# A change to a kernel

A Trainium2 kernel in raw Bass. Each change is traced through the code before it is run; then its result is given, and at the end why.

## The inputs

From the reference program:

~~~python
kernel_name = 'mk_seq_postln_d2_jaxref_r8_99eb1a'
~~~

The reference program's inputs, by name, type and shape:

~~~text
L0_attn_x: float32 [2, 1024, 128]
L0_attn_Wq: float32 [512, 128]
L0_attn_Wk: float32 [512, 128]
L0_attn_Wv: float32 [1024, 128]
L0_attn_Wg: float32 [1024, 128]
L0_attn_Wo: float32 [128, 1024]
L0_attn_gn_weight: float32 [1024]
L0_attn_gn_bias: float32 [1024]
L0_ffn_norm1_w: float32 [128]
L0_ffn_norm2_w: float32 [128]
L0_ffn_Wq: float32 [128, 128]
L0_ffn_Wdkv: float32 [64, 128]
L0_ffn_Wuk: float32 [128, 64]
L0_ffn_Wuv: float32 [128, 64]
L0_ffn_Wo: float32 [128, 128]
L0_ffn_ln_g: float32 [64]
L0_ffn_ln_b: float32 [64]
L0_ffn_gate_w: float32 [4, 128]
L0_ffn_gate_b: float32 [4]
L0_ffn_W1: float32 [4, 512, 128]
L0_ffn_b1: float32 [4, 512]
L0_ffn_W2: float32 [4, 128, 512]
L0_ffn_b2: float32 [4, 128]
L1_attn_Wq: float32 [128, 128]
L1_attn_bq: float32 [128]
L1_attn_Wk: float32 [128, 128]
L1_attn_bk: float32 [128]
L1_attn_Wv: float32 [128, 128]
L1_attn_bv: float32 [128]
L1_attn_Wo: float32 [128, 128]
L1_ffn_weight: float32 [128, 128]
~~~

## The kernel

This version passes the check below. Parts that the changes do not touch are left out, as marked.

~~~python
from contextlib import ExitStack
from itertools import accumulate
import concourse.bass as bass
from concourse import mybir
import numpy as np
F32 = mybir.dt.float32
BF16 = mybir.dt.bfloat16
I32 = mybir.dt.int32
U32 = mybir.dt.uint32
ALU = mybir.AluOpType
ACT = mybir.ActivationFunctionType
AX = mybir.AxisListType
P = 128
B, T = 2, 1024
NT = T // P
NTILE = B * NT
RH, RD, RV = 8, 64, 128
AH, AD = 16, 8
HG = 4
NG = AH // HG
NS = 3
VROWS, VW = 32, AD + 1
KV = 64
NE, HID = 4, 512
EM = HID // P
PARTS = 3
HALF = 64
Q_OF, K_OF = (0, 0, 0, 1, 1, 1, 2), (0, 1, 2, 0, 1, 2, 0)
NPROD = len(Q_OF)
SROWS = NPROD * AD
MROWS = SROWS + PARTS
EROWS = MROWS + 2
RSQRT_SEED = float(0x5F3759DF)
MASKED = -1e30
NEG = -1e9
QSCALE = AD ** -0.5
C = 512
QT = C // P
MAXIMA = HG * QT
O_LAG, N_LAG, Y_LAG = 2, 4, 6
SORTED = NT + NE - 1
W1S = 4
PROBS = 3
def as_bf16(a):
    u = np.ascontiguousarray(a, dtype=np.float32).view(np.uint32)
    half = ((u + 0x7FFF + ((u >> 16) & 1)) >> 16).astype(np.uint16)
    return np.ascontiguousarray(half).view(np.float32)
def constants():
# ... lines 49 to 77 left out
    c["c_kcos"] = np.tile(cos8, (AH, 1)).astype(f)
    c["c_ksin"] = np.tile(sin8, (AH, 1)).astype(f)
# ... lines 80 to 106 left out
def swap_halves(w):
    return w.reshape(AH, 2, AD // 2, -1)[:, ::-1].reshape(AH * AD, -1)
# ... lines 109 to 143 left out
class Arena:
    def __init__(self, tensor, words):
        self.tensor, self.words, self.at, self.most = tensor, words, 0, 0
    def tile(self, *shape, dtype=F32, rows=P):
# ... lines 148 to 153 left out
        if dtype != F32:
            a = a.bitcast(dtype)
        if len(shape) == 1:
            return a
        names = " ".join("abcde"[:len(shape)])
        sizes = {k: s for k, s in zip("abcde", shape)}
        return a.rearrange(f"p ({names}) -> p {names}", **sizes)
def build(nc, d, out, phases=5):
    ctx = ExitStack()
    with ctx:
        words = 52000
        A = Arena(ctx.enter_context(nc.sbuf_tensor("arena", [P, words], F32)), words)
        PS = ctx.enter_context(nc.psum_tensor("banks", [P, 8, 512], F32))
        def sem(name):
            return ctx.enter_context(nc.semaphore(name))
        def bank(b):
            return PS[:, b, :]
        def pair(q):
            return PS[:, 2 * q:2 * q + 2, :].rearrange("p b n -> p (b n)")
        q_dram = nc.dram_tensor("q_products", [2, B, P, NPROD, T], BF16, kind="Internal").ap()
        k_dram = nc.dram_tensor("k_products", [2, B, P, NPROD, T], BF16, kind="Internal").ap()
        xs_dram = [nc.dram_tensor(f"sorted_rows_{b}", [SORTED * P, P + 1], F32, kind="Internal").ap() for b in range(B)]
        ys_dram = [nc.dram_tensor(f"expert_rows_{b}", [T + SORTED * P, P], F32, kind="Internal").ap() for b in range(B)]
        X = A.tile(NTILE, P)
        ident = A.tile(P)
        masks = A.tile(12, P, dtype=BF16)
        identb = masks[:, 9, :]
        stats = A.tile(NTILE, 6)
        mv = A.tile(NTILE, 2)
        newt = A.tile(2, 16)
        rstd = A.tile(16)
        epst = A.tile(2)
        sq = A.tile(P)
        xss, xrr, shift = A.tile(NTILE), A.tile(NTILE), A.tile(NTILE)
        U = A.tile(NTILE, P)
        common_end = A.at
        wqk, wv, wg = A.tile(2 * RH * RD), A.tile(RH * RV), A.tile(RH * RV)
        wo = A.tile(RH, P)
        gn = A.tile(2, RH)
        decay, gchunk = A.tile(RH * P), A.tile(4 * P)
        rcos, rsin = A.tile(NT, RD // 2), A.tile(NT, RD // 2)
        gq, gk = A.tile(RH), A.tile(RH)
        stacks_at = A.at
        XT = A.tile(NTILE, P)
        rc, rs = A.tile(2 * RH * RD), A.tile(2 * RH * RD)
        rot = [A.tile(2 * RH * RD) for _ in range(2)]
        outputs_at = A.at
        qd = [A.tile(RH * RD) for _ in range(2)]
        kd = [A.tile(RH * RD) for _ in range(2)]
        qkT = A.tile(8, P)
        vv = [A.tile(RH, P) for _ in range(2)]
        sm = A.tile(RH, P)
        state = [A.tile(4 * P) for _ in range(2)]
        stdec = A.tile(4 * P)
        oc = [A.tile(RH, P) for _ in range(2)]
        wmean, gvar, grs, gnt = A.tile(RH), A.tile(RH), A.tile(RH), A.tile(2, RH)
        osq = A.tile(RH, P)
        on = A.tile(RH, P)
        sig = A.tile(RH, P)
        ga = A.tile(RH, P)
        uu = A.tile(RH, P)
        retention_end = A.at
        V = A.tile(B, NT, AH, VW)
        mx = [A.tile(2, MAXIMA) for _ in range(2)]
        nm1, nm2 = A.tile(P, rows=MAXIMA), A.tile(P, rows=MAXIMA)
        nmp = [A.tile(PARTS, P, dtype=BF16, rows=MAXIMA) for _ in range(2)]
        pick_at = A.at
        kq = [[A.tile(C) for _ in range(2)] for _ in range(2)]
        hn_at = A.at
        rem = [[A.tile(C) for _ in range(2)] for _ in range(2)]
        parts = [[A.tile(PARTS, C, dtype=BF16) for _ in range(2)] for _ in range(2)]
        lst, lmv = A.tile(QT, 6), [A.tile(QT, 2) for _ in range(2)]
        lvar, lrs, ltmp = ([A.tile(QT) for _ in range(2)] for _ in range(3))
        latent_at = A.at
        wq2, wuk2 = A.tile(2, P), A.tile(2, P, rows=KV)
        wdkv, wuv = A.tile(KV), A.tile(P, rows=KV)
        norms, lnp = A.tile(2), A.tile(2, rows=KV)
        latent_end = A.at
        wout, token, bqs = A.tile(P), A.tile(NT), A.tile(1)
        table_at = A.at
        tab_cos, tab_sin = A.tile(T), A.tile(T)
        group_at = A.at
        hn_, hT = [A.tile(QT, P) for _ in range(2)], [A.tile(C) for _ in range(2)]
        lat, latT = [A.tile(QT, KV) for _ in range(2)], [A.tile(C, rows=KV) for _ in range(2)]
        raw = [[A.tile(C) for _ in range(2)] for _ in range(2)]
        group_end = A.at
        A.at = common_end
        Pr = [A.tile(HG, C) for _ in range(PROBS)]
        assert A.at <= stacks_at
        A.at = stacks_at
        slots = [(A.tile(2, 2, C, dtype=BF16), A.tile(2, T, dtype=BF16)) for _ in range(NS)]
        Qs, Ks = zip(*slots[1:], slots[0])
        assert A.at <= outputs_at
        A.at = outputs_at
        tw, twp, twn = A.tile(P), A.tile(P), A.tile(P)
        tsum, tsc, thalf = A.tile(1), A.tile(1), A.tile(1)
        ones = A.tile(P)
        t_xT = A.tile(NTILE, P)
        osb = A.tile(2, 512)
        rden = A.tile(NT // 2, HG)
        On = A.tile(NT, P)
        OT = A.tile(T)
        h2T, yg = A.tile(T), A.tile(NT, P)
        b2, w2 = A.tile(NE * P), A.tile(NE * EM, P)
        assert A.at <= retention_end
        A.at = table_at
        w1 = [A.tile(HID) for _ in range(W1S)]
        assert A.at <= group_at
        A.at = group_at
        xs, hsT, hid = A.tile(SORTED, P + 1), A.tile(SORTED * P), [A.tile(HID) for _ in range(2)]
        hn = A.tile(NT, P + 1)
        assert A.at <= group_end
        A.at = latent_at
        wqkv, bqk, bv = A.tile(3, P), A.tile(2), A.tile(P)
        gate, enorm = A.tile(NE), A.tile(2)
        assert A.at <= latent_end
        A.at = pick_at
        b1, gateb, steps = A.tile(NE * EM), A.tile(NE), A.tile(NT + SORTED + 1)
        logit, hot, top, left = A.tile(NT, NE), A.tile(NT, NE), A.tile(NT), A.tile(NT)
        hotb = A.tile(NT + 1, NE, dtype=BF16)
        rank, over, need, start = A.tile(NT, NE), A.tile(NE, NT), A.tile(NE), A.tile(NE)
        slot_f, slot_i = A.tile(NT), A.tile(NT, dtype=U32)
        past, whose = A.tile(SORTED + 1, NE - 1), A.tile(SORTED + 1)
        A.at += -A.at % 4
        whose_i = A.tile(2, SORTED + 1, dtype=I32)
        b1_of, pick1 = A.tile(SORTED + 1, EM), A.tile(SORTED + 1, EM)
        assert A.at <= hn_at
        hT1 = [OT[:, c * C:(c + 1) * C] for c in range(2)]
        load = {k: sem("load_" + k) for k in ("x_first", "wqk", "x", "qk", "rest", "gv", "wo", "mask")}
        dve_step, pool_step, act_step = sem("dve_step"), sem("pool_step"), sem("act_step")
        xT_done, xT_copied = sem("xT_done"), sem("xT_copied")
        qk_done, rot_muls, rot_ready = sem("qk_done"), sem("rot_muls"), sem("rot_ready")
        k_rotated, k_first, idle_ready = sem("k_rotated"), sem("k_first"), sem("idle_ready")
        v_done, v_copied = sem("v_done"), sem("v_copied")
# ... lines 288 to 292 left out
        o_rstd, o_normed = sem("o_rstd"), sem("o_normed")
        g_done, g_silu = sem("g_done"), sem("g_silu")
        onT_done, onT_affine, u_ready = sem("onT_done"), sem("onT_affine"), sem("u_ready")
        y_done, y_added = sem("y_done"), sem("y_added")
        ln_rstd, ln_done = sem("ln_rstd"), sem("ln_done")
        stored = sem("stored")
# ... lines 299 to 303 left out
        lat_statted, lat_rooted, lat_ready = sem("lat_statted"), sem("lat_rooted"), sem("lat_ready")
        use_full, use_emptied = sem("bank7_full"), sem("bank7_emptied")
        part_stored = [[sem(f"{w}_parts_stored_{c}") for c in range(2)] for w in "qk"]
        PART_DMAS = (3, 3)
# ... lines 308 to 310 left out
        def chain(eng, s):
            def link(ins):
                counts[s.name] = counts.get(s.name, 0) + 1
                ins.then_inc(s, 1)
                eng.wait_ge(s, counts[s.name])
            return link
        def rsqrt(eng, link, y, v, tmp):
            link(eng.tensor_scalar(y.bitcast(I32), v.bitcast(I32), -0.5, RSQRT_SEED, ALU.mult, ALU.add))
            for k in range(3):
                link(eng.scalar_tensor_tensor(out=tmp, in0=y, scalar=-0.5, in1=y, op0=ALU.mult, op1=ALU.mult))
                link(eng.tensor_tensor(tmp, tmp, v, ALU.mult))
                ins = eng.scalar_tensor_tensor(out=y, in0=tmp, scalar=1.5, in1=y, op0=ALU.add, op1=ALU.mult)
                if k < 2:
                    link(ins)
            return ins
        def root_of(eng, link, y, v, tmp):
            link(eng.tensor_tensor(y, v, epst[:, 1:2].to_broadcast(list(v.shape)), ALU.pow))
            link(eng.tensor_tensor(tmp, y, y, ALU.mult))
            link(eng.tensor_tensor(tmp, tmp, v, ALU.mult))
            link(eng.tensor_scalar(tmp, tmp, -0.5, 1.5, ALU.mult, ALU.add))
            return eng.tensor_tensor(y, y, tmp, ALU.mult)
        def heads(a, n=RH):
            return a.rearrange("p (h v) -> p h v", h=n)
        def spread(a, n, w):
            return a.unsqueeze(2).to_broadcast([P, n, w])
        def statistics(v_, link, lo, hi):
            for i in range(lo, hi):
                ins = v_.bn_stats(stats[:, i, :], X[:, i, :])
            link(ins)
            for i in range(lo, hi):
                ins = v_.bn_aggr(mv[:, i, :], stats[:, i, :])
            link(ins)
        def parted(eng, kind, m):
            if m >= 0:
                eng.wait_ge(pj[kind], m + 1)
        def ready(e, s, n):
            if n >= 1:
                e.wait_ge(s, n)
        def stored_wait(eng, w, i):
            if i >= 2:
                eng.wait_ge(part_stored[w][i % 2], 16 * PART_DMAS[w] * (i // 2))
        def first_of(m):
            return NT - 1 + QT * m
        USES = {(first_of(m) + i // 2, i % 2): (kind, m) for m in range(2)
                for i, kind in enumerate("T A Q S L K KS V".split())}
        USE = {at: i for i, at in enumerate(sorted(USES))}
        def norm1_rooted(link, m):
            g_ = nc.gpsimd
            t = slice(QT * m, QT * (m + 1))
            link(g_.tensor_tensor(xss[:, t], newt[:, 1, t], newt[:, 1, t], ALU.mult))
            link(g_.tensor_tensor(xss[:, t], xss[:, t], mv[:, t, 1], ALU.mult))
            link(g_.tensor_scalar(xss[:, t], xss[:, t], 1e-6, None, ALU.add))
            return root_of(g_, link, xrr[:, t], xss[:, t], newt[:, 0, t])
        def norm1_scaled(m):
            for i in range(QT * m, QT * (m + 1)):
                ins = nc.vector.tensor_scalar(X[:, i, :], X[:, i, :], mv[:, i, 0:1], newt[:, 1, i:i + 1],
                                              ALU.subtract, ALU.mult)
            return ins
        def norm1_made(m):
            for i in range(QT * m, QT * (m + 1)):
                ins = nc.scalar.activation(hn_[m % 2][:, i % QT, :], X[:, i, :], ACT.Copy, scale=xrr[:, i:i + 1])
            return ins
        def latents_rooted(link, m):
            g_, c = nc.gpsimd, m % 2
            link(g_.tensor_scalar(lvar[c], lmv[c][:, :, 1], 1e-5, None, ALU.add))
            return root_of(g_, link, lrs[c], lvar[c], ltmp[c])
        def rotated(link, w, m):
            g_ = nc.gpsimd
            cols = slice(m % 2 * C, (m % 2 + 1) * C)
            link(g_.tensor_tensor(raw[w][0], raw[w][0], tab_cos[:, cols], ALU.mult))
            link(g_.tensor_tensor(raw[w][1], raw[w][1], tab_sin[:, cols], ALU.mult))
            return g_.tensor_tensor(kq[w][m % 2], raw[w][0], raw[w][1], ALU.add)
        def latents_statted(link, m):
            v_, c = nc.vector, m % 2
            for t in range(QT):
                ins = v_.bn_stats(lst[:, t, :], lat[c][:, t, :])
            link(ins)
            for t in range(QT):
                ins = v_.bn_aggr(lmv[c][:, t, :], lst[:, t, :])
            return ins
        def latents_scaled(m):
            c = m % 2
            for t in range(QT):
                ins = nc.vector.tensor_scalar(lat[c][:, t, :], lat[c][:, t, :], lmv[c][:, t, 0:1], lrs[c][:, t:t + 1],
                                              ALU.subtract, ALU.mult)
            return ins
        def gate_product(pe, i):
            for s in range(RH):
                ins = nc.tensor.matmul(bank(s // 4)[:, (s % 4) * P:(s % 4 + 1) * P],
                                       wg[:, s * P:(s + 1) * P], XT[:, i, :], start=True, stop=True)
            ins.then_inc(g_done, 1)
        def project_out(pe, i):
            pe.wait_ge(u_ready, i + 1)
            ready(pe, y_added, i)
            ready(pe, use_emptied, sum(at <= (i + 2, 1) for at in USES))
            for s in range(RH):
                ins = nc.tensor.matmul(bank(7)[:, 0:P], uu[:, s, :], wo[:, s, :],
                                       start=(s == 0), stop=(s == RH - 1))
            ins.then_inc(y_done, 1)
        def turn_normed(pe, i):
            pe.wait_ge(o_normed, i + 1)
            pe.wait_ge(sc_masked, min(i + 2, NTILE))
            for s in range(RH):
                ins = nc.tensor.transpose(bank(4 + s // 4)[:, (s % 4) * P:(s % 4 + 1) * P], on[:, s, :], ident)
            ins.then_inc(onT_done, 1)
        def keep_output(act, i):
            act.wait_ge(o_done, i + 1)
            ready(act, o_normed, i - 1)
            nc.scalar.activation(oc[i % 2].rearrange("p s t -> p (s t)"), pair(1), ACT.Copy).then_inc(o_kept, 1)
            act.wait_ge(o_kept, i + 1)
            ready(act, var_summed, i)
            nc.scalar.activation(osq, oc[i % 2], ACT.Square).then_inc(o_squared, 1)
        def affine(act, i):
            act.wait_ge(onT_done, i + 1)
            ready(act, u_ready, i)
            for s in range(RH):
                ins = nc.scalar.activation(ga[:, s, :], bank(4 + s // 4)[:, (s % 4) * P:(s % 4 + 1) * P],
                                           ACT.Identity, scale=gn[:, 0, s:s + 1], bias=gn[:, 1, s:s + 1])
            ins.then_inc(onT_affine, 1)
        def open_gate(act, i):
            act.wait_ge(g_done, i + 1)
            ready(act, u_ready, i)
            nc.scalar.activation(sig.rearrange("p s t -> p (s t)"), pair(0), ACT.Silu).then_inc(g_silu, 1)
        def sum_squares(dve, i):
            dve.wait_ge(o_squared, i + 1)
            ready(dve, o_rstd, i)
            nc.vector.tensor_reduce(gvar, osq, AX.X, ALU.add).then_inc(var_summed, 1)
        def gated(dve, i):
            dve.wait_ge(onT_affine, i + 1)
            dve.wait_ge(g_silu, i + 1)
            ready(dve, y_done, i)
            nc.vector.tensor_tensor(uu, ga, sig, ALU.mult).then_inc(u_ready, 1)
        def normalise(dve, i):
            dve.wait_ge(o_rstd, i + 1)
            ready(dve, onT_done, i)
            nc.vector.tensor_tensor(on, oc[i % 2], spread(grs, RH, P), ALU.mult).then_inc(o_normed, 1)
        def add_output(dve, link, i):
            v_ = nc.vector
            dve.wait_ge(y_done, i + 1)
            v_.tensor_tensor(X[:, i, :], bank(7)[:, 0:P], X[:, i, :], ALU.add).then_inc(y_added, 1)
            dve.wait_ge(y_added, i + 1)
            link(v_.bn_stats(stats[:, i, :], X[:, i, :]))
            link(v_.bn_aggr(mv[:, i, :], stats[:, i, :]))
        def group_root(pool, link, i):
            g_ = nc.gpsimd
            pool.wait_ge(var_summed, i + 1)
            link(g_.tensor_scalar(gvar, gvar, 1.0 / RV, 1e-5, ALU.mult, ALU.add))
            ready(pool, o_normed, i)
            root_of(g_, link, grs, gvar, gnt[:, 0, :]).then_inc(o_rstd, 1)
        def part0(w, m):
            return nc.scalar.activation(parts[w][m % 2][:, 0, :], kq[w][m % 2], ACT.Copy)
        def remainder(e_, w, m):
            return e_.tensor_tensor(rem[w][m % 2], kq[w][m % 2], parts[w][m % 2][:, 0, :], ALU.subtract)
        def part1(w, m):
            return nc.scalar.activation(parts[w][m % 2][:, 1, :], rem[w][m % 2], ACT.Copy)
        def part2(e_, w, m):
            return e_.tensor_tensor(parts[w][m % 2][:, 2, :], rem[w][m % 2], parts[w][m % 2][:, 1, :], ALU.subtract)
        block = ctx.enter_context(nc.Block())
        @block.sync
        def _(sp):
            sp.dma_start(ident, d["c_ident"]).then_inc(load["x_first"], 16)
            x_in = d["x"].rearrange("(n p) d -> p n d", p=P)
            sp.dma_start(X[:, 0:4, :], x_in[:, 0:4, :]).then_inc(load["x_first"], 16)
            sp.dma_start(wqk, d["r_wqk"]).then_inc(load["wqk"], 16)
            sp.dma_start(rcos, d["c_rcos"]).then_inc(load["qk"], 16)
            sp.dma_start(rsin, d["c_rsin"]).then_inc(load["qk"], 16)
            sp.dma_start(gq, d["c_gq"]).then_inc(load["qk"], 16)
            sp.dma_start(gk, d["c_gk"]).then_inc(load["qk"], 16)
            sp.dma_start(X[:, 4:, :], x_in[:, 4:, :]).then_inc(load["x"], 16)
            sp.dma_start(wv, d["r_wv"]).then_inc(load["gv"], 16)
            sp.dma_start(wg, d["r_wg"]).then_inc(load["gv"], 16)
            sp.dma_start(decay, d["c_decay"].rearrange("p s t -> p (s t)")).then_inc(load["rest"], 16)
            sp.dma_start(gchunk, d["c_gchunk"].rearrange("p s t -> p (s t)")).then_inc(load["rest"], 16)
            sp.dma_start(wo, d["r_wo"]).then_inc(load["wo"], 16)
            sp.dma_start(gn, d["r_gn"]).then_inc(load["wo"], 16)
            sp.dma_start(masks.rearrange("p m q -> p (m q)").bitcast(F32), d["c_mask"].rearrange("p m q -> p (m q)")) \
              .then_inc(load["mask"], 16)
            for t, name in ((tab_cos, "c_kcos"), (tab_sin, "c_ksin"), (wq2, "k_wq"), (wdkv, "k_wdkv"),
                            (wuk2, "k_wuk"), (wuv, "k_wuv"), (wout, "k_wo"), (norms, "k_norm"), (lnp, "k_ln"),
# ... lines 490 to 494 left out
        def _(pe):
            def turn_x(q):
                for k in range(4):
                    i = 4 * q + k
                    ins = nc.tensor.transpose(bank(2 + q)[:, k * P:(k + 1) * P], X[:, i, :], ident)
                ins.then_inc(xT_done, 1)
            def use_bank7(n, slot):
                if (n, slot) not in USES:
                    return
                kind, m = USES[n, slot]
                i, c, bk = USE[n, slot], m % 2, bank(7)
                if i == 0:
                    pe.wait_ge(load2, 160)
                pe.wait_ge(qkT_copied, n + 1)
                ready(pe, use_emptied, i)
                if kind == "T":
                    pe.wait_ge(n1_made, m + 1)
                    for t in range(QT):
                        ins = nc.tensor.transpose(bk[:, t * P:(t + 1) * P], hn_[c][:, t, :], ident)
                elif kind == "A":
                    for t in range(QT):
                        ins = nc.tensor.matmul(bk[:, t * KV:(t + 1) * KV], hT[c][:, t * P:(t + 1) * P], wdkv,
                                               start=True, stop=True)
                elif kind in ("Q", "S"):
                    ins = nc.tensor.matmul(bk, wq2[:, "QS".index(kind), :], hT[c], start=True, stop=True)
                elif kind == "L":
                    pe.wait_ge(lat_ready, m + 1)
                    for t in range(QT):
                        ins = nc.tensor.transpose(bk[0:KV, t * P:(t + 1) * P], lat[c][:, t, :], ident)
                elif kind in ("K", "KS"):
                    ins = nc.tensor.matmul(bk, wuk2[:, ("K", "KS").index(kind), :], latT[c], start=True, stop=True)
                else:
                    for t in range(QT):
                        ins = nc.tensor.matmul(bk[:, t * P:(t + 1) * P], latT[c][:, t * P:(t + 1) * P], wuv,
                                               start=True, stop=True)
                ins.then_inc(use_full, 1)
            def project_qk(n):
                for c in range(2):
                    ins = nc.tensor.matmul(bank(c), XT[:, n, :], wqk[:, c * 512:(c + 1) * 512], start=True, stop=True)
                ins.then_inc(qk_done, 1)
            def idle(n):
                for _ in range(n):
                    nc.tensor.matmul(bank(7)[:, 0:P], uu[:, 0, :], uu[:, 1, :], start=True, stop=True)
            pe.wait_ge(idle_ready, 1)
            idle(6)
            pe.wait_ge(load["x_first"], 32)
            turn_x(0)
            idle(2)
            pe.wait_ge(load["wqk"], 16)
            pe.wait_ge(xT_copied, 1)
            for n in range(-1, NTILE):
                this = 0 <= n < NTILE
                first, last = n % NT == 0, n % NT == NT - 1
                if n == 0:
                    idle(6)
                    pe.wait_ge(rot_muls, 1)
                    project_qk(1)
                    pe.wait_ge(k_rotated, 1)
                if this:
                    pe.wait_ge(rot_ready, n + 1)
                    ready(pe, y_added, n - 2)
                    ready(pe, state_ready, n)
                    for p4 in range(4):
                        nc.tensor.transpose(bank(6)[:, p4 * P:(p4 + 1) * P], qd[n % 2][:, p4 * P:(p4 + 1) * P], ident)
                    for p4 in range(4):
                        ins = nc.tensor.transpose(bank(7)[:, p4 * P:(p4 + 1) * P],
                                                  rot[n % 2][:, 512 + p4 * P:512 + (p4 + 1) * P], ident)
                    ins.then_inc(qkT_done, 1)
                if n + 1 < NTILE and n != 0:
                    ready(pe, g_silu, n - 1)
                    project_qk(n + 1)
                if n == -1:
                    pe.wait_ge(load["x"], 16)
                    for q in range(1, 4):
                        turn_x(q)
                    pe.wait_ge(xT_copied, 4)
                if this:
                    if n == 0:
                        pe.wait_ge(wv_centred, 1)
                    ready(pe, o_kept, n)
# ... lines 575 to 577 left out
                    ins.then_inc(v_done, 1)
                    use_bank7(n, 0)
                    pe.wait_ge(qkT_copied, n + 1)
                    ready(pe, onT_affine, n - 1)
# ... lines 582 to 587 left out
                    pe.wait_ge(v_copied, n + 1)
                    ready(pe, state_ready, n)
                    if not first:
                        for p4 in range(4):
                            for par in range(2):
                                rows = slice(par * RD, (par + 1) * RD)
                                nc.tensor.matmul(bank(2 + par)[:, p4 * P:(p4 + 1) * P], qkT[rows, p4, :],
                                                 state[(n - 1) % 2][rows, p4 * P:(p4 + 1) * P],
                                                 start=(p4 == 0), stop=False, skip_group_check=True)
                i = n - 1
                if 0 <= i < NTILE:
                    if n == 1:
                        pe.wait_ge(load["gv"], 32)
                    if n + 1 < NTILE:
                        pe.wait_ge(rot_muls, n + 2)
                    else:
                        pe.wait_ge(g_silu, i)
                    gate_product(pe, i)
                use_bank7(n, 1)
                if this:
                    if last:
                        nc.tensor.matmul(bank(6)[:, 0:P], ident, ident, start=True, stop=True).then_inc(delta_done, 1)
                    else:
                        if n == 0:
                            pe.wait_ge(k_first, 1)
                        for p4 in range(4):
                            for par in range(2):
                                ins = nc.tensor.matmul(
                                    PS[par * RD:(par + 1) * RD, 6, p4 * P:(p4 + 1) * P],
                                    kd[n % 2][:, (2 * p4 + par) * RD:(2 * p4 + par + 1) * RD],
                                    vv[n % 2][:, 4 * par + p4, :], start=True, stop=True)
                        ins.then_inc(delta_done, 1)
                if this:
                    pe.wait_ge(sc_masked, n + 1)
                    for s in range(RH):
                        ins = nc.tensor.matmul(bank(2 + s // 4)[:, (s % 4) * P:(s % 4 + 1) * P], sm[:, s, :],
                                               vv[n % 2][:, s, :], start=first, stop=True, skip_group_check=not first)
                    ins.then_inc(o_done, 1)
                if n >= 1:
                    turn_normed(pe, n - 1)
                if n >= 2:
                    project_out(pe, n - 2)
        @block.vector
        def _(dve):
            v_ = nc.vector
            link = chain(dve, dve_step)
            dve.wait_ge(load["qk"], 64)
            for n in range(-1, NTILE):
                this = 0 <= n < NTILE
                if n >= 1:
                    sum_squares(dve, n - 1)
                if n + 1 < NTILE:
# ... lines 640 to 648 left out
                    v_.scalar_tensor_tensor(out=rs4[:, :, 0, :], in0=qk4[:, :, 1, :], scalar=-1.0, in1=sinb,
                                            op0=ALU.mult, op1=ALU.mult)
                    v_.tensor_tensor(rs4[:, :, 1, :], qk4[:, :, 0, :], sinb, ALU.mult).then_inc(rot_muls, 1)
                    dve.wait_ge(rot_muls, n + 2)
                    ready(dve, qkT_done, n)
                    v_.tensor_tensor(rot[(n + 1) % 2][:, 512:1024], rc[:, 512:1024], rs[:, 512:1024],
                                     ALU.add).then_inc(k_rotated, 1)
                if n == -1:
                    dve.wait_ge(k_rotated, 1)
                    v_.tensor_tensor(heads(kd[0]), heads(rot[0][:, 512:1024]), spread(gk, RH, RD), ALU.mult) \
                      .then_inc(k_first, 1)
                    dve.wait_ge(load["gv"], 32)
                    link(v_.tensor_reduce(wmean, heads(wv), AX.X, ALU.add))
                    link(v_.tensor_scalar(wmean, wmean, 1.0 / RV, None, ALU.mult))
# ... lines 663 to 665 left out
                if this:
                    if n == 0:
                        dve.wait_ge(load["rest"], 32)
                    dve.wait_ge(sc_done, n + 1)
                    ready(dve, o_done, n)
# ... lines 671 to 688 left out
                for m in range(3):
# ... lines 690 to 697 left out
                    if n == at:
                        pos = USE[at, 1]
                        dve.wait_ge(use_emptied, pos + 1)
                        latents_statted(link, m).then_inc(lat_statted, 1)
                        dve.wait_ge(lat_statted, m + 1)
# ... lines 703 to 713 left out
        def _(pool):
            g_ = nc.gpsimd
            link = chain(pool, pool_step)
            g_.memset(uu[:, 0:2, :], 0.0).then_inc(idle_ready, 1)
            link(g_.memset(epst[:, 1:2], -0.5))
            link(g_.memset(V[:, :, :, :, AD:VW].rearrange("p b t h e -> p (b t h) e"), 1.0))
            pool.wait_ge(load["qk"], 64)
            for n in range(-1, NTILE):
                if 0 <= n < NTILE:
                    if n == 0:
                        pool.wait_ge(load["rest"], 32)
                    ready(pool, state_ready, n)
                    if n % NT:
# ... lines 727 to 738 left out
                if n + 1 < NTILE:
                    m = n + 1
                    pool.wait_ge(rot_muls, m + 1)
                    ready(pool, qkT_done, m - 1)
                    link(g_.tensor_tensor(rot[m % 2][:, 0:512], rc[:, 0:512], rs[:, 0:512], ALU.add))
# ... lines 744 to 749 left out
                for m in range(2):
                    at = first_of(m)
                    if n == at + 2:
                        if m == 0:
                            pool.wait_ge(load2, 160)
                        pool.wait_ge(use_emptied, USE[at + 1, 1] + 1)
                        rotated(link, 0, m).then_inc(pj["q_full"], 1)
                    if n == at + 3:
                        pool.wait_ge(use_emptied, USE[at + 3, 0] + 1)
                        rotated(link, 1, m).then_inc(pj["k_full"], 1)
        @block.scalar
        def _(act):
# ... lines 762 to 767 left out
            def empty_bank7(n, slot):
                if (n, slot) not in USES:
                    return
                kind, m = USES[n, slot]
                i, c, bk = USE[n, slot], m % 2, bank(7)
                if i == 0:
# ... lines 774 to 786 left out
                    ins = s_.activation(raw[1][("K", "KS").index(kind)], bk, ACT.Copy)
                else:
                    ins = s_.activation(V[:, 0, QT * c:QT * (c + 1), :, 0:AD].rearrange("p t h e -> p (t h) e"),
                                        bk.rearrange("p (x e) -> p x e", e=AD), ACT.Copy)
                ins.then_inc(use_emptied, 1)
            act.wait_ge(load["wo"], 32)
            for n in range(NTILE):
                if n >= 1:
                    keep_output(act, n - 1)
                if n < NTILE:
                    act.wait_ge(qkT_done, n + 1)
                    ready(act, o_done, n)
                    s_.activation(qkT.rearrange("p s t -> p (s t)"), pair(3), ACT.Copy).then_inc(qkT_copied, 1)
                if n >= 2:
                    affine(act, n - 2)
                if n < NTILE:
                    act.wait_ge(v_done, n + 1)
                    ready(act, o_done, n - 1)
                    s_.activation(vv[n % 2].rearrange("p s t -> p (s t)"), pair(1), ACT.Copy).then_inc(v_copied, 1)
                empty_bank7(n, 0)
                for m in range(2):
                    at = first_of(m)
                    if n == at + 3:
                        parted(act, "q_full", m)
# ... lines 811 to 844 left out
        GROUPS = [range(4 * g, min(4 * g + 4, SORTED)) for g in range((SORTED + 3) // 4)]
        e_sorted = [sem(f"e_sorted_{b}") for b in range(B)]
        xs_loaded = [[sem(f"sorted_loaded_{b}_{g}") for g in range(len(GROUPS))] for b in range(B)]
        ys_put = [sem(f"expert_rows_put_{b}") for b in range(B)]
        ys_back = [sem(f"expert_rows_back_{h}") for h in range(2)]
        x_summed, x_statted, x_rooted, x1_ready = (sem("x_" + k) for k in ("summed", "statted", "rooted", "scaled"))
        BLOCKS = 2 * B * NG
        MS = 2 * BLOCKS
        BANKS = 4
        S_BANK, SCORES, AV_BANK = 4, 3, 7
        STACK_DMAS, LATE_DMAS = 4, 2
        LOAD_AT = {7: (0, 3), 10: (1, 4), 11: (9, 12)}
        LEADS, AHEAD = (12, 12), 8
        def tiles(m):
            return QT if m < BLOCKS and m % 2 == 0 else NT
        def first_unit(m):
            return sum(tiles(k) for k in range(m))
        us = [(m, j) for m in range(MS) for j in range(tiles(m))]
        NU = len(us)
        CROSS = first_unit(BLOCKS)
        def maxima_of(m, j):
            c = m % 2
            if m < BLOCKS:
                return (QT * (c + 1) - 1 - j % QT, c if j // QT == c else 0)
            return QT * c + j // 2, j % 2
        def queries(m, kt):
            c = m % 2
            return (c * C if m >= BLOCKS else max(kt * P, c * C)), (c + 1) * C
        def narrow(m, kt):
            lo, hi = queries(m, kt)
            return hi - lo <= C // 2
        def narrow_scan(m, j):
            qt, kc = maxima_of(m, j)
            return m < BLOCKS and kc == m % 2 and qt % QT < QT // 2
        score_use, exps_of = {}, []
        for s, (m, kt) in enumerate(us):
            for x in range(HG // 2):
                if x == 0 or not narrow(m, kt):
                    score_use[s, x] = len(exps_of)
                    each = 2 if narrow(m, kt) else 1
                    exps_of += [HG * s + 2 * x + each, HG * s + 2 * x + 2 * each]
        def scanned(u):
            if u < AHEAD:
                return u - AHEAD
            if u < 2 * LEADS[0] - AHEAD:
                return (u - AHEAD) // 2
            if u < CROSS:
                return u - LEADS[0]
            if u < CROSS + NT:
                return CROSS - 7 + (u - CROSS) // 2
            return max(u - LEADS[1], CROSS - 7 + NT // 2)
        def experts_of(b):
# ... lines 897 to 900 left out
            at = [(-7, ("square", (b, 0))), (-6, ("square", (b, 1))), (0, ("square", (b, 2))), (1, ("square", (b, 3))),
                  (1, ("norm", b)), (4, ("H", (b, 0))), (4, ("H", (b, 1))), (5, ("G", b)),
                  (7, ("C", b)), (7, ("sort", b)), (8, ("steer", b)), (9, ("bias", b)), (9, ("base", b))]
            at += [(tile - 1 + max(0, 4 * g // pace - (pace == 4)), ("x", (b, g))) for g in range(len(GROUPS))]
            for i in range(SORTED + 1):
                step = tile + min(i, SORTED - 1) // pace
                at += [(step, ("h", (b, i)))] * (i < SORTED) + [(step, ("y", (b, i - 1)))] * (i > 0)
                at += [(step + 1, ("put", (b, i - 1)))] * (i > 0)
            at += [(end, ("sum", b)), (end + 1, ("stat", (b, 0))), (end + 2 - near, ("stat", (b, 1))),
                   (end + 2 - near, ("root", b))]
            for c, k in enumerate((one, two)):
# ... lines 912 to 929 left out
        def order():
# ... lines 931 to 952 left out
            for step, e in ((-13, ("ones", 0)), (-12, ("L", 0)), (-11, ("L", 1)), (-11, ("Ls", 0)), (-10, ("W", 0)), (-9, ("Ls", 1)), (-9, ("T", 0)),
                            (-8, ("T", 1)), (-8, ("P", 0)), (-8, ("R", 0)), (-7, ("P", 1)), (-6, ("R", 1)), (-5, ("Rs", 0)),
                            (-4, ("L", 2)), (-4, ("Rs", 1)), (-2, ("Ls", 2)), (-1, ("Ta", 2)), (-1, ("P", 2)), (-1, ("R", 2))):
                after.setdefault(NU + step, []).append(e)
            assert max(map(len, scans.values())) <= HG // 2
            seq = []
            for s in range(min(after), NU + 1):
                pairs = [("A", (u, x)) for u in scans.get(s, []) for x in range(1 if narrow_scan(*us[u]) else 2)]
                for x in range(2):
                    if (s, x) in score_use:
                        seq.append(("S", (s, x)))
                    seq += pairs[(x * len(pairs) + 1) // 2:((x + 1) * len(pairs) + 1) // 2]
                    if -6 <= s < 0:
                        seq.append(("warm", 2))
# ... lines 967 to 974 left out
        RINGED = "A M O N Y W T Ta P H G C x h y D k q v T0 Q QS lat KL K KS V0".split()
        BY_ACT, BY_BOTH = "M H x k q Ta T0 Q QS lat KL K KS V0".split(), "h"
# ... lines 977 to 979 left out
        home, before = [], []
        held = [None] * BANKS
        for r in range(len(ring)):
            age = [-1 if u is None else u for u in held]
            if wide[r]:
# ... lines 985 to 998 left out
        def emptied(eng, items):
            of_dve = [by_dve[r] for r in items if ring[r][0] not in BY_ACT]
            of_act = [by_act[r] for r in items if ring[r][0] in BY_ACT or ring[r][0] in BY_BOTH]
            if of_dve:
                eng.wait_ge(ring_dve, max(of_dve))
            if of_act:
                eng.wait_ge(ring_act, max(of_act))
        def taken(eng, kind, k):
            emptied(eng, [place[kind, k]])
        def scored(m):
            return HG * first_unit(m + 1)
        def rows_of(b, i):
            return slice(i * P, (i + 1) * P)
        def attention():
            def ring_bank(r):
                return home[r]
# ... lines 1015 to 1053 left out
                def load_picks_of(b):
                    sp.dma_start(gateb, d["e_gateb"].to_broadcast([P, NE])).then_inc(load_picks, 16)
                    sp.dma_start(steps, d["c_steps"].to_broadcast([P, NT + SORTED + 1])).then_inc(load_picks, 16)
                    sp.dma_start(b1, d["e_b1"]).then_inc(load_picks, 16)
                def load_sorted(b):
                    sp.wait_ge(e_sorted[b], 16 * NT)
                    if b:
                        sp.wait_ge(ys_put[b - 1], 16 * SORTED)
                    rows = xs_dram[b].rearrange("(i p) o -> p i o", p=P)
                    for g, tiles_ in enumerate(GROUPS):
                        t = slice(tiles_[0], tiles_[-1] + 1)
                        sp.dma_start(xs[:, t, :], rows[:, t, :]).then_inc(xs_loaded[b][g], 16)
                def load_steer(b):
                    sp.wait_ge(e_steered, b + 1)
                    _, values = nc.values_load_multi_w_load_instructions(
                        whose_i[0:1, 0, :], (mybir.EngineType.SP,), min_val=0, max_val=(NE - 1) * HID,
                        skip_runtime_bounds_check_because="a count of at most 3 of 3 comparisons, times 512")
                    return values
                def load_w1(b, i, steer):
                    z = b * SORTED + i
                    if z >= W1S:
                        sp.wait_ge(ring_full, place["h", divmod(z - W1S, SORTED)] + 1)
                    sp.dma_start(w1[z % W1S], d["e_w1"][:, bass.ds(steer[i], HID)]).then_inc(load_w1s[z % W1S], 16)
                def fetch_rows(b):
                    sp.wait_ge(ys_put[b], 16 * SORTED)
                    sp.wait_ge(x_summed, 2 * b)
                    rows = ys_dram[b][0:T].rearrange("(t p) o -> p t o", p=P)
                    for c in range(2):
                        t = slice(QT * c, QT * (c + 1))
                        sp.dma_start(yg[:, t, :], rows[:, t, :]).then_inc(ys_back[c], 16)
                def load_all(n):
                    load_stack(n, 0)
                    load_stack(n, 1)
                def route(b, paced):
                    steer = load_steer(b)
                    load_sorted(b)
                    for i in range(W1S):
                        sp.wait_ge(score_done, HG * (paced + i // 2))
                        load_w1(b, i, steer)
                    for i in range(W1S, SORTED):
                        load_w1(b, i, steer)
# ... lines 1095 to 1138 left out
            def _(pool):
                g_ = nc.gpsimd
                link = chain(pool, pool_step)
                for kind, k in order():
# ... lines 1143 to 1195 left out
                    elif kind == "put":
                        b, i = k
                        taken(pool, "y", k)
                        g_.indirect_dma_start(ys_dram[b], bass.IndirectOffsetOnAxis(xs[:, i, P:].bitcast(U32), 0),
                                              xs[:, i, 0:P], None).then_inc(ys_put[b], 16)
                    elif kind == "sum":
                        for c in range(2):
                            t = slice(k * NT + QT * c, k * NT + QT * (c + 1))
# ... lines 1204 to 1243 left out
            def _(pe):
                pe.wait_ge(load["mask"], 16)
                def warm(bk, n):
                    for _ in range(n):
                        nc.tensor.matmul(bk, identb, masks[:, 4:8, :].rearrange("p m q -> p (m q)"), start=True, stop=True)
                steer = [None] * B
                why = "a count of at most 3 of 3 comparisons, times 512"
                for kind, k in order():
                    if kind in RINGED:
                        r = place[kind, k]
                        bk = bank(ring_bank(r))
                        emptied(pe, before[r])
                        for q in (q for q, u in opened.items() if u == r):
                            pe.wait_ge(o_kept if q >= 2 else g_silu, NTILE)
                    if kind == "D16a":
                        pe.wait_ge(g_silu, k)
                        gate_product(pe, k)
                    elif kind == "D16b":
                        project_out(pe, k - 1)
                    elif kind == "warm":
                        warm(bank(6), k)
                    elif kind == "D16c":
                        turn_normed(pe, k)
                    elif kind == "D17a":
                        project_out(pe, k)
                    elif kind == "A":
# ... lines 1270 to 1508 left out
            def _(act):
                link = chain(act, act_step)
                s_ = nc.scalar
                for kind, k in order():
                    if kind == "D16a":
                        keep_output(act, k)
                    elif kind == "D16b":
                        affine(act, k - 1)
                        open_gate(act, k)
                    elif kind == "D17a":
                        affine(act, k)
                    elif kind == "S":
                        s, x = k
# ... lines 1522 to 1605 left out
                    elif kind == "x":
                        b, g = k
                        r = place[kind, k]
                        act.wait_ge(ring_full, r + 1)
                        w = len(GROUPS[g]) * P
                        s_.activation(hsT[:, g * C:g * C + w], bank(ring_bank(r))[:, 0:w], ACT.Copy,
                                      scale=enorm[:, 1:2]).then_inc(ring_act, 1)
# ... lines 1613 to 1660 left out
                def shifted(lo, hi):
                    return v_.scalar_tensor_tensor(out=shift[:, lo:hi], in0=mv[:, lo:hi, 0], scalar=-1.0,
                                                   in1=newt[:, 1, lo:hi], op0=ALU.mult, op1=ALU.mult)
                def scaled(kind, k):
                    lo, hi = k * QT, (k + 1) * QT
                    if k >= B:
                        shifted(lo + QT // 2, hi).then_inc(x2_shift if kind[0] == "L" else t_shift, 1)
                    for i in range(lo, lo + QT // 2 if k >= B or kind[0] == "R" else hi):
                        ins = v_.tensor_scalar(X[:, i, :], X[:, i, :], mv[:, i, 0:1], newt[:, 1, i:i + 1],
                                               ALU.subtract, ALU.mult)
                    ins.then_inc(x2_ready if kind[0] == "L" else t_normed, 1)
# ... lines 1672 to 1863 left out
        def load_ones(sp, k):
            for r in range(2):
                k_rows = Ks[k][HALF * r + SROWS:HALF * r + EROWS].rearrange("p x t -> p (x t)").bitcast(F32)
                q_rows = Qs[k][HALF * r + MROWS:HALF * r + EROWS].rearrange("p c x t -> p (c x t)").bitcast(F32)
                sp.dma_start(k_rows, d["c_krows"]).then_inc(ones_loaded[k], 16)
                sp.dma_start(q_rows, d["c_qrows"]).then_inc(ones_loaded[k], 16)
        def finish():
            @block.sync
            def _(sp):
                rows = out.rearrange("(n p) d -> p n d", p=P)
                for q in range(NTILE // QT):
                    t = slice(q * QT, (q + 1) * QT)
                    sp.wait_ge(t_normed, q + 1)
                    if q < B:
                        sp.wait_ge(t_odd, q + 1)
                    else:
                        sp.wait_ge(t_late, q - B + 1)
                    sp.dma_start(rows[:, t, :], X[:, t, :]).then_inc(stored, 16)
                sp.wait_ge(stored, 16 * NTILE // QT)
# ... lines 1883 to 1885 left out
_OUT = (B, T, P)
def kernel(**inputs):
    import concourse.bacc as _bacc
    from concourse.bass_utils import run_bass_kernel_spmd as _run
    nc = _bacc.Bacc("TRN2", target_bir_lowering=False, num_devices=1)
    arrays = layout(inputs)
    d = {k: nc.dram_tensor(k, v.shape, mybir.dt.from_np(v.dtype), kind="ExternalInput").ap()
         for k, v in arrays.items()}
    out = nc.dram_tensor("out", (B * T, P), F32, kind="ExternalOutput").ap()
    build(nc, d, out)
    r = _run(nc, [arrays], core_ids=[0])
    return r.results[0]["out"].reshape(_OUT)
~~~

## The check

Each version is built for the chip and then run in the instruction-level simulator with its race detector on. The run must end, and the outputs must be finite and agree with the reference within bounds. A version can fail by a data race, a semaphore race, a deadlock, NaN or inf, wrong values, a read of memory that it has not written, or a refusal by the build. The simulator fills memory that was never written with NaN and refuses most reads of bytes that still belong to an earlier tile. The race detector takes semaphore waits and drains, with what follows from them, as order. Queue order serves between TensorE's matmuls and transposes, except in the row-tile case below; on another engine it does not order a compute instruction's write after an earlier compute instruction's read, whatever the distance. It also counts as data races, when nothing orders them, two engines on one PSUM bank and 32-partition quadrant, reads included; two matmuls from different row tiles of one tiling mode into one bank and quadrant; and two Pool instructions in which different Q7 cores both read or both write the same 16 partitions, the cores being counted from each operand's start partition. A wait on an engine's compute instruction covers its earlier compute instructions. Most reads of SBUF or PSUM bytes last written under another tensor's name are refused, padding included.

## Change 1, to the kernel above

~~~diff
--- before.py
+++ after.py
@@ -399,12 +399,17 @@
                 ins = nc.tensor.matmul(bank(s // 4)[:, (s % 4) * P:(s % 4 + 1) * P],
                                        wg[:, s * P:(s + 1) * P], XT[:, i, :], start=True, stop=True)
             ins.then_inc(g_done, 1)
+        def y_bank(i):
+            return 0 if i < NTILE - 2 else 7
         def project_out(pe, i):
             pe.wait_ge(u_ready, i + 1)
             ready(pe, y_added, i)
-            ready(pe, use_emptied, sum(at <= (i + 2, 1) for at in USES))
+            if i < NTILE - 2:
+                pe.wait_ge(g_silu, i + 2)
+            else:
+                ready(pe, use_emptied, len(USES))
             for s in range(RH):
-                ins = nc.tensor.matmul(bank(7)[:, 0:P], uu[:, s, :], wo[:, s, :],
+                ins = nc.tensor.matmul(bank(y_bank(i))[:, 0:P], uu[:, s, :], wo[:, s, :],
                                        start=(s == 0), stop=(s == RH - 1))
             ins.then_inc(y_done, 1)
         def turn_normed(pe, i):
@@ -447,7 +452,7 @@
         def add_output(dve, link, i):
             v_ = nc.vector
             dve.wait_ge(y_done, i + 1)
-            v_.tensor_tensor(X[:, i, :], bank(7)[:, 0:P], X[:, i, :], ALU.add).then_inc(y_added, 1)
+            v_.tensor_tensor(X[:, i, :], bank(y_bank(i))[:, 0:P], X[:, i, :], ALU.add).then_inc(y_added, 1)
             dve.wait_ge(y_added, i + 1)
             link(v_.bn_stats(stats[:, i, :], X[:, i, :]))
             link(v_.bn_aggr(mv[:, i, :], stats[:, i, :]))
@@ -552,7 +557,7 @@
                     pe.wait_ge(k_rotated, 1)
                 if this:
                     pe.wait_ge(rot_ready, n + 1)
-                    ready(pe, y_added, n - 2)
+                    ready(pe, use_emptied, sum(at <= (n - 1, 1) for at in USES))
                     ready(pe, state_ready, n)
                     for p4 in range(4):
                         nc.tensor.transpose(bank(6)[:, p4 * P:(p4 + 1) * P], qd[n % 2][:, p4 * P:(p4 + 1) * P], ident)
@@ -562,6 +567,7 @@
                     ins.then_inc(qkT_done, 1)
                 if n + 1 < NTILE and n != 0:
                     ready(pe, g_silu, n - 1)
+                    ready(pe, y_added, n - 2)
                     project_qk(n + 1)
                 if n == -1:
                     pe.wait_ge(load["x"], 16)
@@ -594,16 +600,6 @@
                                 nc.tensor.matmul(bank(2 + par)[:, p4 * P:(p4 + 1) * P], qkT[rows, p4, :],
                                                  state[(n - 1) % 2][rows, p4 * P:(p4 + 1) * P],
                                                  start=(p4 == 0), stop=False, skip_group_check=True)
-                i = n - 1
-                if 0 <= i < NTILE:
-                    if n == 1:
-                        pe.wait_ge(load["gv"], 32)
-                    if n + 1 < NTILE:
-                        pe.wait_ge(rot_muls, n + 2)
-                    else:
-                        pe.wait_ge(g_silu, i)
-                    gate_product(pe, i)
-                use_bank7(n, 1)
                 if this:
                     if last:
                         nc.tensor.matmul(bank(6)[:, 0:P], ident, ident, start=True, stop=True).then_inc(delta_done, 1)
@@ -617,6 +613,17 @@
                                     kd[n % 2][:, (2 * p4 + par) * RD:(2 * p4 + par + 1) * RD],
                                     vv[n % 2][:, 4 * par + p4, :], start=True, stop=True)
                         ins.then_inc(delta_done, 1)
+                i = n - 1
+                if 0 <= i < NTILE:
+                    if n == 1:
+                        pe.wait_ge(load["gv"], 32)
+                    if n + 1 < NTILE:
+                        pe.wait_ge(rot_muls, n + 2)
+                    else:
+                        pe.wait_ge(g_silu, i)
+                        pe.wait_ge(y_added, n - 2)
+                    gate_product(pe, i)
+                use_bank7(n, 1)
                 if this:
                     pe.wait_ge(sc_masked, n + 1)
                     for s in range(RH):
@@ -793,12 +800,12 @@
             for n in range(NTILE):
                 if n >= 1:
                     keep_output(act, n - 1)
+                if n >= 2:
+                    affine(act, n - 2)
                 if n < NTILE:
                     act.wait_ge(qkT_done, n + 1)
                     ready(act, o_done, n)
                     s_.activation(qkT.rearrange("p s t -> p (s t)"), pair(3), ACT.Copy).then_inc(qkT_copied, 1)
-                if n >= 2:
-                    affine(act, n - 2)
                 if n < NTILE:
                     act.wait_ge(v_done, n + 1)
                     ready(act, o_done, n - 1)
@@ -1257,6 +1264,7 @@
                             pe.wait_ge(o_kept if q >= 2 else g_silu, NTILE)
                     if kind == "D16a":
                         pe.wait_ge(g_silu, k)
+                        pe.wait_ge(y_added, k - 1)
                         gate_product(pe, k)
                     elif kind == "D16b":
                         project_out(pe, k - 1)
~~~

### Trace

1. Hunks in order.
- `y_bank(i)` is added: 0 for i < 14, else 7 (NTILE = 16).
- `project_out` writes `bank(y_bank(i))[:, 0:P]`. Its `use_emptied` wait becomes `g_silu >= i + 2` for i < 14, and `use_emptied >= len(USES)` after that.
- `add_output` reads the same bank.
- PE loop top: `y_added` wait replaced by `use_emptied`, counting uses up to (n-1, 1).
- `project_qk(n + 1)`: a wait `y_added, n - 2` is added.
- `gate_product(n-1)` and `use_bank7(n, 1)` move behind the delta matmuls. At n = 15 there is a new `y_added` wait.
- ACT: `affine(n-2)` moves before the qkT copy.
- PE `D16a`: `y_added >= k - 1` is added.

2. Who else uses bank 0? `project_qk` writes banks 0 and 1, and DVE reads them up to `rot_muls`. `gate_product` writes both, and ACT reads them in `open_gate` (`pair(0)`, `g_silu`). The projection is now a third writer, read by DVE under `y_added`. The Trainium skill's PSUM page counts any two engines on one bank and quadrant as a collision, so each handover needs a semaphore.

3. Gate to projection. At trip n, PE runs gate(n-1), then `project_out(n-2)`. The latter waits `g_silu >= n`, and increment number n is that of `open_gate(n-1)`, the reader of exactly that gate. n = 2: gate(1), `g_silu >= 2`. n = 8: gate(7), `g_silu >= 8`. n = 15: gate(14), then i = 13 waits 15. Closed by `pe.wait_ge(g_silu, i + 2)`.

4. Projection to the next writer. The last projection before trip n is i = n-3, and its read is increment n-2. `project_qk(n + 1)` waits `y_added, n - 2`: n = 3 waits 1, n = 8 waits 6, n = 14 waits 12. At n = 1 and 2 no earlier projection exists. At n = 15 there is no `project_qk`, and gate(14) is the next writer; it waits 13, which covers i = 12. Projection 13 then writes bank 0, and `D16a` is the next writer. The pairing of `keep_output(k)`, `affine(k-1)` and `open_gate(k)` after a loop ending in `keep_output(14)` and `affine(13)` gives k = 15, so it waits 14, covering i = 13.

5. QK product to gate. For n <= 14 `rot_muls >= n + 2` remains in the moved block. That increment is on the last printed DVE multiply on those banks, and a wait covers the engine's earlier instructions. At n = 15 the block waits `g_silu >= 14`, the reader of gate(13). All waits moved with the block, `load["gv"]` at n = 1 included.

6. Accumulation bits. `start=(s == 0)` clears the has_written bits of the whole of bank 0. The gate values there have already been read, and nothing else writes bank 0 between s = 0 and s = 7. The eight matmuls are full K = 128 in one queue, so they add correctly.

7. Bank 7 without the top `y_added` wait. Projections 0 to 13 no longer touch it. The transposes of trip n must follow earlier uses: n = 8 counts (7,0) and (7,1), waiting 2; n = 15 counts all up to (14,1), waiting 16. The previous qkT copy is covered by `qkT_copied >= n` in trip n-1. Within a trip, `use_bank7` still waits `qkT_copied` and its own index. Projection 14 is first to use bank 7 as y: `use_emptied >= 16` plus trip 15's `qkT_copied >= 16` order it. Projection 15 waits `y_added >= 15`. `len(USES)` is 8 kinds times 2 = 16, so the wait can be met.

8. Moved delta block. It writes bank 6, whose ACT read was waited through `qkT_copied`, and `v_copied` was waited earlier too. It needs nothing from the gate product. The following output matmuls go to banks 2 and 3 as full-row matmuls after the 64-row state matmuls. The move changes only what stands between them and adds no same-mode row-tile pair on one bank.

9. Does `affine(n-2)` before the qkT copy close a cycle? It waits `onT_done >= n - 1`, which `turn_normed(n-2)` gives at the end of PE trip n-1. PE reaches its trip-n transposes only after that, so this turn cannot depend on the trip-n copy. Its `u_ready >= n - 2` was already needed by `project_out(n-3)` in PE trip n-1. `ga` therefore stays protected and no cycle appears.

10. Does `g_silu >= n` in `project_out(n-2)` close a cycle? `open_gate(n-1)` needs `g_done >= n`, issued earlier in the same PE trip, and `u_ready >= n - 1`, which the projection already awaited. `gated(n-2)` needs `y_done >= n - 2`, from PE trip n-1. The attention pairing places `open_gate(n-1)` in ACT trip n. Its exact place is in left-out lines (811 to 844), as are some DVE lines around `add_output`. A cycle would need ACT to wait, before that gate, on DVE work behind `add_output(n-2)`; no printed line shows this.

11. Does the moved `y_added` wait block DVE? The same value was demanded earlier in the same PE trip, before the same `project_qk`, so it is no stronger. At `D16a`, `y_added >= 14` is what `project_out(14)` requires in `D16b`. `add_output(13)` needs `project_out(13)`, issued before `D16a`. Items between D16a and D16b are in the left-out part of `order`; no printed dependency turns this into a cycle.

12. Entry to attention. Ring items opening banks 0 and 1 wait `g_silu >= 16`, whose gate(15) follows `y_added >= 14` on PE; the last bank-0 projection is therefore covered. Projections 14 and 15 stay in bank 7 as in the original, so the handover to the AV bank keeps its users.

13. Legality. `add_output` has one PSUM and one SBUF input, and the projection's fp32 output is 128 columns in one bank. There is no new tile, and each projection is read from the bank `y_bank` wrote.

14. Weighing. The riskiest new access is the projection's write to bank 0 between the ACT gate read and the next QK product. It is closed on one side by `pe.wait_ge(g_silu, i + 2)` and on the other by `ready(pe, y_added, n - 2)` with its two tail counterparts. The only residue is a wait cycle through left-out ACT and DVE lines. The forecast is that the version passes.

Verdict before the run: it passes the check (chance of passing: 84 in 100).

### Result

The version passed the check. It also gave the right result on a Trainium2 chip.

## Why change 1 passed

A near version failed with a data race:

~~~text
PsumBankConflict: PSUM bank conflict (core 0): PE WRITE(banks) and the earlier DVE READ(banks) both use PSUM bank 0, partitions 0-31, and nothing orders them: the earlier instruction is DVE instruction #249 and engine PE is only synchronized with DVE instructions through #248.
Prior Instruction I-2025 : DVE TensorTensor wait:S[y_done]>=13 out=[dt.float32@arena_set+1536:[[52000, 128], [1, 128]]] in=[dt.float32@banks_set:[[4096, 128], [1, 128]], dt.float32@arena_set+1536:[[52000, 128], [1, 128]]] op=AluOpType.add  update:S[y_added]++1
[cut]
~~~

From that version to this one:

~~~diff
--- before.py
+++ after.py
@@ -601,14 +601,4 @@
                                                  state[(n - 1) % 2][rows, p4 * P:(p4 + 1) * P],
                                                  start=(p4 == 0), stop=False, skip_group_check=True)
-                i = n - 1
-                if 0 <= i < NTILE:
-                    if n == 1:
-                        pe.wait_ge(load["gv"], 32)
-                    if n + 1 < NTILE:
-                        pe.wait_ge(rot_muls, n + 2)
-                    else:
-                        pe.wait_ge(g_silu, i)
-                    gate_product(pe, i)
-                use_bank7(n, 1)
                 if this:
                     if last:
@@ -624,4 +614,15 @@
                                     vv[n % 2][:, 4 * par + p4, :], start=True, stop=True)
                         ins.then_inc(delta_done, 1)
+                i = n - 1
+                if 0 <= i < NTILE:
+                    if n == 1:
+                        pe.wait_ge(load["gv"], 32)
+                    if n + 1 < NTILE:
+                        pe.wait_ge(rot_muls, n + 2)
+                    else:
+                        pe.wait_ge(g_silu, i)
+                        pe.wait_ge(y_added, n - 2)
+                    gate_product(pe, i)
+                use_bank7(n, 1)
                 if this:
                     pe.wait_ge(sc_masked, n + 1)
~~~

The easiest place to break is the tail of the loop. `project_out(12)` runs at the end of trip 14 and writes bank 0, because `y_bank(12)` is 0. DVE's `add_output(12)` reads it and makes `y_added` 13. For n up to 14 the next bank-0 writer is `project_qk(n + 1)`, guarded by `ready(pe, y_added, n - 2)`, but at n = 15 `if n + 1 < NTILE` is false. `gate_product(14)` is then the next writer, and `g_silu` at 14 does not cover that DVE read: `open_gate(13)` waits only `u_ready` at 13, which `gated(12)` gives before the read. `pe.wait_ge(y_added, n - 2)` waits 13 and closes it.

The near version lacks that line in the `else` branch. Its message names a DVE add with `wait:S[y_done]>=13` and `arena_set+1536`, which is 12 × 128, so X tile 12. The PE write it races with is likely from `gate_product(14)`; the message does not name that instruction.

The same diff moves the block behind the delta matmuls. The move alone gives PE no wait on that DVE read. Whether the wait would pass in the old position is not run.

The deciding rule comes from the check and the message: two engines on one bank and quadrant need an order. The Trainium skill's PSUM page states the same hazard for hardware. This version was also right on the chip; the near version on a chip is not run.

The trace in hindsight. The forecast was right. Step 4 decided it: at n = 15 "gate(14) is the next writer; it waits 13, which covers i = 12", the handover whose DVE read the near version's message names. 

Steps 10 and 11 left a wait cycle open through left-out ACT and DVE lines and `order`; the completed run settles that none blocks it. Step 4's `D16a` value of k = 15 was inferred from a pairing, since the printed lines of `order` do not give k. Step 12 also rested on `opened`, whose making is not printed.

To carry over. When an accumulator is moved into a PSUM bank shared with other products, find the next writer after each read, and do so again for the last trip, where a skipped `project_qk` takes its wait away with it.
